# A change to a kernel

A Trainium2 kernel in raw Bass. Each change is traced through the code before it is run; then its result is given, and at the end why.

## The inputs

The reference program's inputs, by name, type and shape:

~~~text
L0_attn_x: float32 [2, 2048, 128]
L0_attn_Wdt: float32 [128, 128]
L0_attn_bdt: float32 [128]
L0_attn_WB: float32 [16, 128]
L0_attn_WC: float32 [16, 128]
L0_attn_A_log: float32 [128, 16]
L0_attn_Dp: float32 [128]
L0_ffn_router_w: float32 [64, 128]
L0_ffn_correction_bias: float32 [64]
L0_ffn_up_w: float32 [64, 128, 64]
L0_ffn_down_w: float32 [64, 64, 128]
L0_ffn_shared_up_w: float32 [128, 256]
L0_ffn_shared_down_w: float32 [256, 128]
~~~

## The kernel

This version passes the check below. Parts that the changes do not touch are left out, as marked.

~~~python
from contextlib import ExitStack
import numpy as np
import concourse.bass as bass
from concourse import mybir
F32 = mybir.dt.float32
F32R = mybir.dt.float32r
BF16 = mybir.dt.bfloat16
I32 = mybir.dt.int32
ALU = mybir.AluOpType
ACT = mybir.ActivationFunctionType
AX = mybir.AxisListType
P = 128
LOG1P = [0.999999970540657, -0.49999501516787703, 0.33319271342517287, -0.24844369892616386,
         0.19111431081225275, -0.13674769707020493, 0.07836166803754308, -0.029588507405152252,
         0.005253457800249444]
NORM_LIMIT = 20.0
SAFE_SQUARE = NORM_LIMIT * NORM_LIMIT * 0.99
DT_MID, DT_HALF = (0.1 + 0.001) / 2, (0.1 - 0.001) / 2
def layer_program(nc, x_in, wdt_in, bdt_in, wb_in, wc_in, alog_in, dp_in, rw_in, cbias_in,
                  up_in, down_in, sup_in, sdown_in, out):
    BATCH, SEQ, D = x_in.shape
    N = wb_in.shape[0]
    E, _, I = up_in.shape
    SH = sup_in.shape[1]
    T = BATCH * SEQ
    CT = 512
    NCH = T // CT
    CPB = SEQ // CT
    KB = CT // P
    PAIRS = E // 2
    SHP = SH // P
    SLOTS = PAIRS + SHP
    QUARTERS = 4
    G, TOPG = 8, 4
    EG = E // G
    x_flat = x_in.rearrange("b l d -> (b l) d")
    out_flat = out.rearrange("b l d -> (b l) d")
    def x_chunk(c):
        return x_flat[bass.ds(c * CT, CT), :].rearrange("(k p) d -> p k d", p=P)
    def out_chunk(c):
        return out_flat[bass.ds(c * CT, CT), :].rearrange("(k p) d -> p k d", p=P)
    def col(v):
        return v.rearrange("(p a) -> p a", a=1)
    with ExitStack() as ctx:
        def sb(name, shape, dt=F32):
            return ctx.enter_context(nc.sbuf_tensor(name, shape, dt))
        def sem(name):
            return ctx.enter_context(nc.semaphore(name))
        up_hi, up_lo = sb("up_hi", [P, E * I], F32R), sb("up_lo", [P, E * I], F32R)
# ... lines 50 to 52 left out
        proj_hi, proj_lo = sb("proj_hi", [P, 3, P], F32R), sb("proj_lo", [P, 3, P], F32R)
        onehot_e = sb("onehot_e", [P, E, I], F32R)
        onehot_bc = sb("onehot_bc", [P, 2 * N], F32R)
        ident = sb("ident", [P, P])
        a16 = sb("a16", [P, N])
        dtbias, dtmid = sb("dtbias", [P, 1]), sb("dtmid", [P, 1])
        bdt, dp = sb("bdt", [P, 1]), sb("dp", [P, 1])
        keep = sb("keep", [P, NCH])
        cbias = sb("cbias", [P, E])
        halves = sb("halves", [P, KB])
        dt_all, dtx_all, rest = sb("dt_all", [P, T]), sb("dtx_all", [P, T]), sb("rest", [P, T])
# ... lines 64 to 70 left out
        zt, wexp, poly, zpos = sb("zt", [P, CT]), sb("wexp", [P, CT]), sb("poly", [P, CT]), sb("zpos", [P, CT])
# ... lines 72 to 86 left out
        prod, yacc = sb("prod", [P, 2, CT]), sb("yacc", [P, CT])
        ot, xr, res = sb("ot", [P, CT]), sb("xr", [P, KB, D]), sb("res", [P, KB, D])
        gmax = sb("gmax", [P, NCH])
        gm1, gmt, flag = sb("gm1", [P, 1]), sb("gmt", [1, 1]), sb("flag", [1, 1], I32)
        colb = sb("colb", [P, 2, P], F32R)
        ones = relu[:, 0, 0:P]
        bcs, hs, da = (relu[:, 1, o:o + 2 * w].rearrange("p (b n) -> p b n", b=2)
                       for o, w in ((0, 2 * N), (128, N), (192, N)))
        junk, ss, nrm, scl = sb("junk", [P, 2, N]), sb("ss", [P, 2]), sb("nrm", [P, 2]), sb("scl", [P, 2])
        up_raw = rest
        small = dt_all[:, 0:3 * P].rearrange("p (a k) -> p a k", a=3)
        sup_raw = dt_all[:, 3 * P:3 * P + SH]
        alog = dt_all[:, 1024:1024 + N]
        th = dt_all[:, 1088:1088 + N]
        ea = dt_all[:, 1152:1152 + N]
        ident_r = dtx_all[:, 0:P]
        oh64 = dtx_all[:, P:P + E]
        smallt = dtx_all[:, 512:512 + 3 * P]
        def bank(name):
            return ctx.enter_context(nc.psum_tensor(name, [P, CT], F32))
        U = [bank("U0"), bank("U1")]
        CB = bank("CB")
        DN = bank("DN")
        BB, BCC = bank("BB"), bank("BCC")
        GR = bank("GR")
        M = bank("M")
        w_small, w_late, w_sdown = sem("w_small"), sem("w_late"), sem("w_sdown")
        w_up = [sem(f"w_up{q}") for q in range(QUARTERS)]
        w_down = [sem(f"w_down{q}") for q in range(QUARTERS)]
        const_ready, pool_init = sem("const_ready"), sem("pool_init")
        wt_ready, proj_ready, up_high, up_split, act_init, dve_init = (
            sem("wt_ready"), sem("proj_ready"), sem("up_high"), sem("up_split"), sem("act_init"), sem("dve_init"))
# ... lines 119 to 122 left out
        z_done, z_copied, sp_ready, th_ready, dt_ready, dtx_ready = (
            sem("z_done"), sem("z_copied"), sem("sp_ready"), sem("th_ready"),
            sem("dt_ready"), sem("dtx_ready"))
        bc_done, bchi_ready, bclo_ready = sem("bc_done"), sem("bchi_ready"), sem("bclo_ready")
        lg_done, lg_copied, lgt_done, sig_exp = sem("lg_done"), sem("lg_copied"), sem("lgt_done"), sem("sig_exp")
        poly_added, poly_scaled = sem("poly_added"), sem("poly_scaled")
        sig_one, sig_ready, sfc_ready = sem("sig_one"), sem("sig_ready"), sem("sfc_ready")
        cc_ready, ct_done, chi_ready, clo_ready = sem("cc_ready"), sem("ct_done"), sem("chi_ready"), sem("clo_ready")
        up_done, relu_done, sq_done, cb_done, mul_done, down_done = (
            sem("up_done"), sem("relu_done"), sem("sq_done"), sem("cb_done"), sem("mul_done"), sem("down_done"))
        tanh_done, exp_done, bb_done, bcc_done, db_done, scan_done = (
            sem("tanh_done"), sem("exp_done"), sem("bb_done"), sem("bcc_done"), sem("db_done"), sem("scan_done"))
        ym_done, yacc_done, carry_done, gram_done = (
            sem("ym_done"), sem("yacc_done"), sem("carry_done"), sem("gram_done"))
        dn_copied = sem("dn_copied")
        ot_ready, ot_done, res_ready, diag_done, gmax_done = (
            sem("ot_ready"), sem("ot_done"), sem("res_ready"), sem("diag_done"), sem("gmax_done"))
        g_end, flag_ready = sem("g_end"), sem("flag_ready")
        ot_begun = sem("ot_begun")
        passed = sem("passed")
        s_step_dve = sem("s_step_dve")
        s_col, s_bc, s_exp, s_ss, s_norm, s_sqrt, s_ot, s_otd, s_res, s_store, s_xr = (
            sem("s_col"), sem("s_bc"), sem("s_exp"), sem("s_ss"), sem("s_norm"),
            sem("s_sqrt"), sem("s_ot"), sem("s_otd"), sem("s_res"), sem("s_store"), sem("s_xr"))
        def wait(eng, s, value):
            if not isinstance(value, int) or value > 0:
                eng.wait_ge(s, value)
        def alone(eng):
            eng.sem_inc(passed, 1)
        def act_at(slot):
            return zt[:, :] if slot == SLOTS - 1 else act[:, slot % 3, :]
        def sl(c):
            return bass.ds(c * CT, CT)
        def par(c):
            return bass.ds((c % 2) * CT, CT)
        STEPS = len(LOG1P) - 1
        DVE_PREP = 22
        POOL_PREP = 2
        class Chain:
            def __init__(self, eng, s, base):
                self.eng, self.s, self.base, self.n = eng, s, base, 0
            def then(self, ins):
                ins.then_inc(self.s, 1)
                self.n += 1
            def wait(self, by_itself=False):
                wait(self.eng, self.s, self.base + self.n)
                if by_itself:
                    alone(self.eng)
        block = ctx.enter_context(nc.Block())
        @block.sync
        def _(sp):
            sp.dma_start(xs[:, :, :], x_chunk(0)).then_inc(x_loaded, 16)
            for r in range(P // (2 * N)):
                sp.dma_start(small[2 * N * r:2 * N * r + N, 1, :], wb_in).then_inc(w_small, 16)
                sp.dma_start(small[2 * N * r + N:2 * N * (r + 1), 1, :], wc_in).then_inc(w_small, 16)
            sp.dma_start(small[:, 0, :], wdt_in).then_inc(w_small, 16)
            for r in range(P // E):
                sp.dma_start(small[E * r:E * (r + 1), 2, :], rw_in).then_inc(w_small, 16)
            sp.dma_start(alog, alog_in).then_inc(w_late, 16)
            sp.dma_start(bdt[:, :], col(bdt_in)).then_inc(w_late, 16)
            sp.dma_start(dp[:, :], col(dp_in)).then_inc(w_late, 16)
            sp.dma_start(cbias[:, :], cbias_in.rearrange("(a e) -> a e", a=1).broadcast_to([P, E])).then_inc(w_late, 16)
            sp.dma_start(sup_raw, sup_in).then_inc(w_late, 16)
            for q in range(QUARTERS):
                e0, e1 = q * E // QUARTERS, (q + 1) * E // QUARTERS
                sp.dma_start(up_raw[:, e0 * I:e1 * I].rearrange("p (e i) -> p e i", i=I),
                             up_in[e0:e1].rearrange("e h i -> h e i")).then_inc(w_up[q], 16)
                sp.dma_start(down[:, e0 // 2:e1 // 2, :],
                             down_in[e0:e1].rearrange("(j e) i h -> (e i) j h", e=2)).then_inc(w_down[q], 16)
            sp.dma_start(sdown[:, :, :], sdown_in.rearrange("(j p) h -> p j h", p=P)).then_inc(w_sdown, 16)
            def transfers(c, first, last):
                if not first:
                    sp.dma_start(xr[:, :, :], x_chunk(c - 1)).then_inc(xr_loaded, 16)
                if not last:
                    wait(sp, xn_ready, c + 1)
                    alone(sp)
                    sp.dma_start(xs[:, :, :], x_chunk(c + 1)).then_inc(x_loaded, 16)
                if not first:
                    wait(sp, res_ready, c)
                    alone(sp)
                    sp.dma_start(out_chunk(c - 1), res[:, :, :]).then_inc(stored, 16)
                    sp.wait_ge(stored, 16 * c)
                    alone(sp)
            transfers(0, True, False)
            with sp.Fori(1, NCH - 1) as c:
                transfers(c, False, False)
            transfers(NCH - 1, False, True)
            transfers(NCH, False, True)
            sp.wait_ge(flag_ready, 1)
            safe = sp.value_load(flag[0:1, 0:1])
            with sp.If(safe == 0):
                with sp.Fori(0, NCH) as c:
                    sp.dma_start(xr[:, :, :], x_chunk(c)).then_inc(s_xr, 16)
                    sp.wait_ge(s_res, c + 1)
                    alone(sp)
                    sp.dma_start(out_chunk(c), res[:, :, :]).then_inc(s_store, 16)
                    sp.wait_ge(s_store, 16 * (c + 1))
                    alone(sp)
        @block.gpsimd
        def _(pool):
            g = nc.gpsimd
            n_init = [0]
            def init(ins):
                ins.then_inc(pool_init, 1)
                n_init[0] += 1
                pool.wait_ge(pool_init, n_init[0])
# ... lines 229 to 240 left out
            g.memset(gmt[:, :], 0.0).then_inc(const_ready, 1)
            def prep(pc, slot):
                chain = chains["p"]
                if slot == 1:
                    pool.wait_ge(var_ready, pc + 1)
                    alone(pool)
                    chain.then(g.tensor_scalar(vare[:, :], mv[:, :, 1], 1e-5, None, ALU.add))
                    chain.wait(True)
                    g.tensor_tensor(rstd[:, :], vare[:, :], halves[:, :], ALU.pow).then_inc(rstd_ready, 1)
                if slot == 7:
                    pool.wait_ge(xlo_ready, pc + 1)
                    pool.wait_ge(xhi_ready, pc + 1)
                    alone(pool)
                    chain.then(g.tensor_tensor(xt[:, :], x_hi[:, par(pc)].bitcast(F32),
                                               x_lo[:, par(pc)].bitcast(F32), ALU.add))
                k, odd = divmod(slot - 11, 2)
                if 0 <= k < STEPS and not odd:
                    pool.wait_ge(poly_added, pc * STEPS + k + 1)
                    g.tensor_tensor(poly[:, :], poly[:, :], wexp[:, :], ALU.mult).then_inc(poly_scaled, 1)
                if slot == 11 + 2 * STEPS:
                    pool.wait_ge(poly_scaled, (pc + 1) * STEPS)
                    g.tensor_tensor(poly[:, :], poly[:, :], zpos[:, :], ALU.add).then_inc(sp_ready, 1)
                if slot == 17:
                    pool.wait_ge(sig_ready, pc + 1)
                    alone(pool)
                    g.tensor_tensor(sfc[:, :, :], sig[:, :, :], cbias[:, :].unsqueeze(1).broadcast_to([P, KB, E]),
                                    ALU.add).then_inc(sfc_ready, 1)
                if slot == 30:
                    pool.wait_ge(dt_ready, pc + 1)
                    alone(pool)
                    if isinstance(pc, int) and pc == 0:
                        pool.wait_ge(up_split, 1)
                    g.tensor_tensor(rest[:, sl(pc)], xt[:, :], dp[:, 0:1].broadcast_to([P, CT]), ALU.mult)
                    g.tensor_tensor(dtx_all[:, sl(pc)], dt_all[:, sl(pc)], xt[:, :], ALU.mult).then_inc(dtx_ready, 1)
            def split_up(q):
                cols = slice(q * E * I // QUARTERS, (q + 1) * E * I // QUARTERS)
                pool.wait_ge(up_high, q + 1)
                g.tensor_tensor(up_lo[:, cols], up_raw[:, cols], up_hi[:, cols].bitcast(F32),
                                ALU.subtract).then_inc(up_split, 1)
            def out_begin(c):
                wait(pool, yacc_done, (c + 1) * (N - 1))
                alone(pool)
                g.tensor_tensor(ot[:, :], rest[:, sl(c)], yacc[:, :], ALU.add).then_inc(ot_begun, 1)
            def out_end(c):
                pool.wait_ge(dn_copied, c + 1)
                pool.wait_ge(ot_begun, c + 1)
                alone(pool)
                g.tensor_tensor(rest[:, sl(c)], rest[:, sl(c)], zt[:, :], ALU.add)
                g.tensor_tensor(ot[:, :], ot[:, :], zt[:, :], ALU.add).then_inc(ot_ready, 1)
            def main(c, slot):
                if slot % 2 == 0 and 2 <= slot <= 2 * N:
                    n = slot // 2 - 1
                    pool.wait_ge(scan_done, c * N + n + 1)
                    alone(pool)
                    nxt = NCH - 1 if isinstance(c, int) and c == NCH - 1 else c + 1
                    g.tensor_tensor(carry[:, n:n + 1], h[:, n % 2, CT - 1:CT], keep[:, bass.ds(nxt, 1)],
                                    ALU.mult).then_inc(carry_done, 1)
                    if n:
                        pool.wait_ge(ym_done, c * N + n + 1)
                        wait(pool, yacc_done, c * (N - 1) + n - 1)
                        g.tensor_tensor(yacc[:, :], yacc[:, :], prod[:, n % 2, :], ALU.add).then_inc(yacc_done, 1)
            chains = {}
            def chunk(c, first, last):
                if not last:
                    chains["p"] = Chain(pool, pool_prep, (c + 1) * POOL_PREP)
                for slot in range(SLOTS):
                    if slot == 0 and not first:
                        out_begin(c - 1)
                    if first and slot in (2, 6, 10):
                        split_up(1 + (slot - 2) // 4)
                    if slot == 3 and not first:
                        out_end(c - 1)
                    main(c, slot)
                    if not last:
                        prep(c + 1, slot)
                assert last or chains["p"].n == POOL_PREP, chains["p"].n
            chains["p"] = Chain(pool, pool_prep, 0)
            for slot in range(SLOTS):
                if slot == 28:
                    split_up(0)
                if slot == 17:
                    pool.wait_ge(w_late, 5 * 16)
                prep(0, slot)
            chunk(0, True, False)
            with pool.Fori(1, NCH - 1) as c:
                chunk(c, False, False)
            chunk(NCH - 1, False, True)
            out_begin(NCH - 1)
            out_end(NCH - 1)
        @block.scalar
        def _(act_e):
            a = nc.scalar
            def late():
              act_e.wait_ge(w_late, 5 * 16)
              a.activation(th, alog, ACT.Tanh, scale=0.1).then_inc(act_init, 1)
              act_e.wait_ge(act_init, 1)
              a.activation(ea, th, ACT.Exp, scale=10.0).then_inc(act_init, 1)
              a.activation(sup_hi[:, :], sup_raw, ACT.Copy).then_inc(act_init, 1)
            act_e.wait_ge(wt_ready, 3)
            a.activation(proj_hi[:, :, :].rearrange("p a k -> p (a k)"), M[:, 0:3 * P], ACT.Copy).then_inc(proj_ready, 1)
            def prep(pc, slot):
                if slot == 6:
                    act_e.wait_ge(xt_done, pc + 1)
                    alone(act_e)
                    a.activation(x_hi[:, par(pc)], M[:, :], ACT.Copy).then_inc(xhi_ready, 1)
                if slot == 11:
                    act_e.wait_ge(lg_done, pc + 1)
                    a.activation(logit[:, :], M[:, :], ACT.Copy).then_inc(lg_copied, 1)
                if slot == 13:
                    act_e.wait_ge(lgt_done, pc + 1)
                    a.activation(sig[:, :, :].rearrange("p k e -> p (k e)"), M[:, 0:KB * E], ACT.Exp,
                                 scale=-1.0).then_inc(sig_exp, 1)
                    act_e.wait_ge(sig_exp, pc + 1)
                    alone(act_e)
                    a.activation(sig[:, :, :], sig[:, :, :], ACT.Copy, bias=1.0).then_inc(sig_one, 1)
                if slot == 9:
                    act_e.wait_ge(z_done, pc + 1)
                    wait(act_e, sp_ready, pc)
                    if not isinstance(pc, int) or pc > 1:
                        act_e.wait_ge(ot_ready, pc - 1)
                    a.activation(zt[:, :], M[:, :], ACT.Identity, bias=bdt[:, 0:1]).then_inc(z_copied, 1)
                    act_e.wait_ge(z_copied, pc + 1)
                    a.activation(wexp[:, :], zt[:, :], ACT.Abs).then_inc(act_prep, 1)
                if slot == 10:
                    a.activation(zpos[:, :], zt[:, :], ACT.Relu)
                    act_e.wait_ge(act_prep, 2 * pc + 1)
                    a.activation(wexp[:, :], wexp[:, :], ACT.Exp, scale=-1.0).then_inc(act_prep, 1)
                    act_e.wait_ge(act_prep, 2 * pc + 2)
                    alone(act_e)
                    if not isinstance(pc, int) or pc > 1:
                        act_e.wait_ge(gmax_done, pc - 1)
                    a.activation(poly[:, :], wexp[:, :], ACT.Copy, scale=LOG1P[-1], bias=LOG1P[-2]).then_inc(poly_added, 1)
                k, odd = divmod(slot - 12, 2)
                if 0 <= k < STEPS - 1 and not odd:
                    act_e.wait_ge(poly_scaled, pc * STEPS + k + 1)
                    a.activation(poly[:, :], poly[:, :], ACT.Copy, bias=LOG1P[STEPS - 2 - k]).then_inc(poly_added, 1)
                if slot == 16:
                    act_e.wait_ge(bc_done, pc + 1)
                    alone(act_e)
                    a.activation(bc_all[:, sl(pc)], M[:, :], ACT.Copy).then_inc(bchi_ready, 1)
                if slot == 28:
                    act_e.wait_ge(sp_ready, pc + 1)
                    a.activation(zt[:, :], poly[:, :], ACT.Tanh, scale=0.5 / DT_HALF,
                                 bias=dtbias[:, 0:1]).then_inc(th_ready, 1)
                if slot == 29:
                    act_e.wait_ge(th_ready, pc + 1)
                    alone(act_e)
                    a.activation(dt_all[:, sl(pc)], zt[:, :], ACT.Identity, scale=2.0 * DT_HALF,
                                 bias=dtmid[:, 0:1]).then_inc(dt_ready, 1)
                if slot == 32:
                    act_e.wait_ge(ct_done, pc + 1)
                    alone(act_e)
                    a.activation(comb[:, par(pc)], M[:, :], ACT.Copy).then_inc(chi_ready, 1)
            def main(c, slot):
                s = c * SLOTS + slot
                n = slot // 2
                act_e.wait_ge(up_done, s + 1)
                wait(act_e, sq_done, s - 1)
                a.activation(relu[:, slot % 2, :], U[slot % 2][:, :], ACT.Relu).then_inc(relu_done, 1)
                if n < N and slot % 2 == 0:
                    wait(act_e, scan_done, c * N + n - 1)
                    alone(act_e)
                    a.activation(decay[:, n % 2, :], dt_all[:, sl(c)], ACT.Tanh, scale=a16[:, n:n + 1]).then_inc(tanh_done, 1)
                if n < N and slot % 2 == 1:
                    act_e.wait_ge(tanh_done, c * N + n + 1)
                    a.activation(decay[:, n % 2, :], decay[:, n % 2, :], ACT.Exp, scale=16.0).then_inc(exp_done, 1)
                act_e.wait_ge(relu_done, s + 1)
                if slot < PAIRS:
                    wait(act_e, mul_done, c * PAIRS + slot - 1)
                    dst = sq[:, slot % 2, :]
                else:
                    act_e.wait_ge(down_done, s - 2)
                    if slot == SLOTS - 1:
                        act_e.wait_ge(dt_ready, c + 1)
                    dst = act_at(slot)
                a.activation(dst, relu[:, slot % 2, :], ACT.Square).then_inc(sq_done, 1)
            def dn_copy(c):
                act_e.wait_ge(down_done, (c + 1) * SLOTS)
                a.activation(zt[:, :], DN[:, :], ACT.Copy).then_inc(dn_copied, 1)
            def split_up(q):
                cols = slice(q * E * I // QUARTERS, (q + 1) * E * I // QUARTERS)
                act_e.wait_ge(w_up[q], 16)
                a.activation(up_hi[:, cols], up_raw[:, cols], ACT.Copy).then_inc(up_high, 1)
            def chunk(c, first, last):
                for slot in range(SLOTS):
                    if slot == 3 and not first:
                        dn_copy(c - 1)
                    if slot == 0:
                        act_e.wait_ge(dt_ready, c + 1)
                    main(c, slot)
                    if not last:
                        prep(c + 1, slot)
            for slot in range(SLOTS):
                if slot == 7:
                    late()
                if slot in (14, 18, 22, 26):
                    split_up((slot - 14) // 4)
                if slot == 28:
                    act_e.wait_ge(dve_init, 4)
                prep(0, slot)
            chunk(0, True, False)
            with act_e.Fori(1, NCH - 1) as c:
                chunk(c, False, False)
            chunk(NCH - 1, False, True)
            dn_copy(NCH - 1)
            act_e.wait_ge(flag_ready, 1)
            safe = act_e.value_load(flag[0:1, 0:1])
            with act_e.If(safe == 0):
                with act_e.Fori(0, SEQ) as t:
                    for b in range(2):
                        i = a.activation(da[:, b, :], a16[:, :], ACT.Tanh, scale=dt_all[:, bass.ds(t + b * SEQ, 1)])
                    i.then_inc(s_exp, 1)
                    act_e.wait_ge(s_exp, 2 * t + 1)
                    a.activation(da[:, :, :], da[:, :, :], ACT.Exp, scale=16.0).then_inc(s_exp, 1)
                    act_e.wait_ge(s_norm, t + 1)
                    a.activation(nrm[:, :], M[:, 64:66], ACT.Sqrt).then_inc(s_sqrt, 1)
        @block.vector
        def _(dve):
            v = nc.vector
            v.memset(dtbias[:, :], -0.5 * DT_MID / DT_HALF).then_inc(dve_init, 1)
            v.memset(dtmid[:, :], DT_MID).then_inc(dve_init, 1)
            dve.wait_ge(const_ready, 1)
            v.tensor_copy(onehot_bc[:, :], oh64[:, 0:2 * N])
            def constants(slot):
                if slot == 2:
                    dve.wait_ge(proj_ready, 1)
                    v.tensor_tensor(proj_lo[:, :, :].rearrange("p a k -> p (a k)"), M[:, 0:3 * P],
                                    proj_hi[:, :, :].rearrange("p a k -> p (a k)").bitcast(F32),
                                    ALU.subtract).then_inc(proj_ready, 1)
                if slot == 8:
                    dve.wait_ge(act_init, 3)
                    v.tensor_scalar(a16[:, :], ea, -1.0 / 16, None, ALU.mult).then_inc(dve_init, 1)
                    v.tensor_tensor(sup_lo[:, :], sup_raw, sup_hi[:, :].bitcast(F32), ALU.subtract)
                if slot == 14:
                    v.tensor_copy(onehot_e[:, :, :], oh64.unsqueeze(2).broadcast_to([P, E, I])).then_inc(dve_init, 1)
            def dup(t, n):
                return t.unsqueeze(2).broadcast_to([P, KB * G, n])
            RECIP_AT = {14: [0], 15: [1, 2], 16: [3]}
            def prep(pc, slot):
                ch = chains["v"]
                def op(f, *args, **kw):
                    ch.wait(f in (v.max, v.match_replace))
                    ch.then(f(*args, **kw))
                if slot == -0.5:
# ... lines 485 to 487 left out
                    ch.then(i)
                    ch.wait(True)
                    for k in range(KB):
                        i = v.bn_aggr(mv[:, k, :], stats[:, k, :])
# ... lines 492 to 499 left out
                if slot == 7:
                    dve.wait_ge(xhi_ready, pc + 1)
                    v.tensor_tensor(x_lo[:, par(pc)], M[:, :], x_hi[:, par(pc)].bitcast(F32),
                                    ALU.subtract).then_inc(xlo_ready, 1)
                if slot == 17:
                    dve.wait_ge(bchi_ready, pc + 1)
                    v.tensor_tensor(bc_all[E:P, sl(pc)], M[E:P, :], bc_all[E:P, sl(pc)].bitcast(F32),
                                    ALU.subtract).then_inc(bclo_ready, 1)
                for k in RECIP_AT.get(slot, []):
                    if k == 0:
# ... lines 510 to 533 left out
                if slot == 21:
                    ch.wait(True)
                    for k in range(KB):
                        i = v.max(gtop[:, k, :], g1a[:, k * G:(k + 1) * G])
# ... lines 538 to 540 left out
                if slot == 22:
                    ch.wait(True)
                    for k in range(KB):
                        groups = slice(k * G, (k + 1) * G)
# ... lines 545 to 554 left out
                if slot in (24, 25):
                    ch.wait(True)
                    for k in range(KB // 2) if slot == 24 else range(KB // 2, KB):
                        i = v.max(top8[:, k, :], masked[:, k, :])
                    ch.then(i)
                if slot in (25.5, 26.5):
                    ch.wait(True)
                    for k in range(KB // 2) if slot == 25.5 else range(KB // 2, KB):
                        i = v.match_replace(out=picked[:, k, :], in_to_replace=top8[:, k, :],
# ... lines 564 to 582 left out
                if slot == 33:
                    dve.wait_ge(chi_ready, pc + 1)
                    v.tensor_tensor(comb[E:P, par(pc)], M[E:P, :], comb[E:P, par(pc)].bitcast(F32),
                                    ALU.subtract).then_inc(clo_ready, 1)
            def mul(c, slot):
                s = c * SLOTS + slot
                m = c * PAIRS + slot
                dve.wait_ge(sq_done, s + 1)
                dve.wait_ge(cb_done, m + 1)
                wait(dve, down_done, s - 2)
                v.tensor_tensor(act_at(slot), sq[:, slot % 2, :], CB[:, :], ALU.mult).then_inc(mul_done, 1)
            def ymul(c, n):
                dve.wait_ge(scan_done, c * N + n + 1)
                dve.wait_ge(bcc_done, c * N + n + 1)
                if n == 0:
                    wait(dve, ot_begun, c)
                    dst = yacc[:, :]
                else:
                    wait(dve, yacc_done, c * (N - 1) + n - 2)
                    dst = prod[:, n % 2, :]
                v.tensor_tensor(dst, h[:, n % 2, :], BCC[:, :], ALU.mult).then_inc(ym_done, 1)
            diag = poly[:, :].rearrange("p (k t) -> p k t", k=KB)
            def norms(c, part):
                if part == 0:
                    dve.wait_ge(gram_done, (c + 1) * N)
                    v.tensor_tensor(diag, GR[:, :].rearrange("p (k t) -> p k t", k=KB),
                                    ident[:, :].unsqueeze(1).broadcast_to([P, KB, P]), ALU.mult).then_inc(diag_done, 1)
                else:
                    dve.wait_ge(diag_done, c + 1)
                    v.tensor_reduce(gmax[:, bass.ds(c, 1)], diag, axis=AX.XY, op=ALU.max).then_inc(gmax_done, 1)
            def result(c):
                dve.wait_ge(ot_done, c + 1)
                dve.wait_ge(xr_loaded, 16 * (c + 1))
                v.tensor_tensor(res[:, :, :], M[:, :].rearrange("p (k d) -> p k d", k=KB), xr[:, :, :],
                                ALU.add).then_inc(res_ready, 1)
            chains = {}
            def chunk(c, first, last):
                if not last:
                    chains["v"] = Chain(dve, dve_prep, (c + 1) * DVE_PREP)
                for slot in range(SLOTS):
                    n = slot // 2
                    if slot == 0:
                        dve.wait_ge(dtx_ready, c + 1)
                    if 1 <= slot <= PAIRS:
                        mul(c, slot - 1)
                    if slot % 2 == 0 and 1 <= n <= N:
                        ymul(c, n - 1)
                    if slot == 0 and not first:
                        norms(c - 1, 0)
                    if not last:
                        prep(c + 1, slot - 0.5)
                    if slot == 5 and not first:
                        result(c - 1)
                    if slot % 2 == 0 and n < N:
                        dve.wait_ge(bb_done, c * N + n + 1)
                        wait(dve, scan_done, c * N + n)
                        v.tensor_tensor(db[:, :], dtx_all[:, sl(c)], BB[:, :], ALU.mult).then_inc(db_done, 1)
                    if slot == 9 and not first:
                        norms(c - 1, 1)
                    if slot % 2 == 1 and n < N:
                        dve.wait_ge(db_done, c * N + n + 1)
                        dve.wait_ge(exp_done, c * N + n + 1)
                        wait(dve, gram_done, c * N + n - 1)
                        wait(dve, carry_done, c * N + max(n - 1, 0))
                        initial = 0.0 if first else carry[:, n:n + 1]
                        v.tensor_tensor_scan(h[:, n % 2, :], decay[:, n % 2, :], db[:, :], initial,
                                             ALU.mult, ALU.add).then_inc(scan_done, 1)
                    if not last:
                        prep(c + 1, slot)
                assert last or chains["v"].n == DVE_PREP, chains["v"].n
            chains["v"] = Chain(dve, dve_prep, 0)
            for slot in range(SLOTS):
                prep(0, slot - 0.5)
                constants(slot)
                prep(0, slot)
            chunk(0, True, False)
            with dve.Fori(1, NCH - 1) as c:
                chunk(c, False, False)
            chunk(NCH - 1, False, True)
            norms(NCH - 1, 0)
            norms(NCH - 1, 1)
            result(NCH - 1)
            dve.wait_ge(gmax_done, NCH)
            v.tensor_reduce(gm1[:, :], gmax[:, :], axis=AX.X, op=ALU.max).then_inc(g_end, 1)
            dve.wait_ge(g_end, 2)
            v.tensor_reduce(gmt[:, :], GR[0:1, 0:P], axis=AX.X, op=ALU.max).then_inc(g_end, 1)
            dve.wait_ge(g_end, 3)
            v.tensor_scalar(flag[:, :], gmt[:, :], SAFE_SQUARE, None, ALU.is_lt).then_inc(flag_ready, 1)
            dve.wait_ge(flag_ready, 1)
            safe = dve.value_load(flag[0:1, 0:1])
            with dve.If(safe == 0):
                v.memset(ones[:, :], 1.0)
                v.memset(hs[:, :, :], 0.0).then_inc(s_step_dve, 1)
                STEP = 11
                with dve.Fori(0, SEQ) as t:
                    cnt = [0]
                    def link(ins):
                        ins.then_inc(s_step_dve, 1)
                        cnt[0] += 1
                    def linked():
                        dve.wait_ge(s_step_dve, t * STEP + cnt[0] + 1)
# ... lines 684 to 717 left out
                with dve.Fori(0, NCH) as c:
                    v.tensor_tensor(ot[:, :], rest[:, sl(c)], dt_all[:, sl(c)], ALU.add).then_inc(s_ot, 1)
                    dve.wait_ge(s_otd, c + 1)
                    dve.wait_ge(s_xr, 16 * (c + 1))
                    v.tensor_tensor(res[:, :, :], M[:, :].rearrange("p (k d) -> p k d", k=KB), xr[:, :, :],
                                    ALU.add).then_inc(s_res, 1)
        @block.tensor
        def _(pe):
            mm = nc.tensor.matmul
            def three(dst, hi, lo, cols, start=True, stop=True):
                mm(dst, hi, x_hi[:, cols], start=start, stop=False)
                mm(dst, hi, x_lo[:, cols], start=False, stop=False)
                return mm(dst, lo, x_hi[:, cols], start=False, stop=stop)
            def transposes(src):
                for k in range(KB):
                    i = nc.tensor.transpose(M[:, k * P:(k + 1) * P], src(k), ident[:, :])
                return i
            pe.wait_ge(const_ready, 1)
            pe.wait_ge(w_small, 16 * (2 * (P // (2 * N)) + 1 + P // E))
            for k in range(3):
                nc.tensor.transpose(M[:, k * P:(k + 1) * P], small[:, k, :], ident[:, :]).then_inc(wt_ready, 1)
            def prep(pc, slot):
                if slot == 6:
                    pe.wait_ge(xn_ready, pc + 1)
                    if not isinstance(pc, int) or pc > 1:
                        pe.wait_ge(res_ready, pc - 1)
                    transposes(lambda k: xn[:, k, :]).then_inc(xt_done, 1)
                if slot == 8:
                    pe.wait_ge(xlo_ready, pc + 1)
                    three(M[:, :], proj_hi[:, 0, :], proj_lo[:, 0, :], par(pc)).then_inc(z_done, 1)
                if slot == 10:
                    pe.wait_ge(z_copied, pc + 1)
                    three(M[:, :], proj_hi[:, 2, :], proj_lo[:, 2, :], par(pc)).then_inc(lg_done, 1)
                if slot == 12:
                    pe.wait_ge(lg_copied, pc + 1)
                    alone(pe)
                    for k in range(KB):
                        i = nc.tensor.transpose(M[:, k * E:(k + 1) * E], logit[0:E, k * P:(k + 1) * P], ident[0:E, 0:E])
                    i.then_inc(lgt_done, 1)
                if slot == 15:
                    pe.wait_ge(sig_exp, pc + 1)
                    three(M[:, :], proj_hi[:, 1, :], proj_lo[:, 1, :], par(pc)).then_inc(bc_done, 1)
                if slot == 32:
                    pe.wait_ge(cc_ready, pc + 1)
                    transposes(lambda k: cc[:, k, :, :].rearrange("p r e -> p (r e)")).then_inc(ct_done, 1)
            def down_mm(c, slot):
                s = c * SLOTS + slot
                if slot < PAIRS:
                    pe.wait_ge(mul_done, c * PAIRS + slot + 1)
                    w, a = down[:, slot, :], act_at(slot)
                else:
                    pe.wait_ge(sq_done, s + 1)
                    w, a = sdown[:, slot - PAIRS, :], act_at(slot)
                mm(DN[:, :], w, a, start=slot == 0, stop=slot == SLOTS - 1).then_inc(down_done, 1)
            def cb_mm(c, slot):
                wait(pe, mul_done, c * PAIRS + slot)
                mm(CB[:, :], onehot_e[:, 2 * slot:2 * slot + 2, :].rearrange("p e i -> p (e i)"),
                   comb[:, par(c)], start=True, stop=True).then_inc(cb_done, 1)
            def gram(c, n):
                pe.wait_ge(scan_done, c * N + n + 1)
                if n == 0:
                    wait(pe, diag_done, c)
                pe.wait_ge(ym_done, c * N + n + 1)
                top = h[:, n % 2, :].bitcast(BF16).rearrange("p (t two) -> p t two", two=2)
                for k in range(KB):
                    hb = top[:, k * P:(k + 1) * P, 1]
                    i = mm(GR[:, k * P:(k + 1) * P], hb, hb, start=n == 0 and k == 0,
                           stop=n == N - 1 and k == KB - 1, skip_group_check=True)
                i.then_inc(gram_done, 1)
            def chunk(c, first, last):
                for slot in range(SLOTS):
                    s = c * SLOTS + slot
                    n = slot // 2
                    if slot == 0:
                        pe.wait_ge(xlo_ready, c + 1)
                    if first and slot % (PAIRS // QUARTERS) == 0 and slot < PAIRS:
                        pe.wait_ge(up_split, slot // (PAIRS // QUARTERS) + 1)
                    wait(pe, relu_done, s - 1)
                    w = slice(slot * P, (slot + 1) * P)
                    if slot < PAIRS:
                        three(U[slot % 2][:, :], up_hi[:, w], up_lo[:, w], par(c)).then_inc(up_done, 1)
                    else:
                        w = slice((slot - PAIRS) * P, (slot - PAIRS + 1) * P)
                        three(U[slot % 2][:, :], sup_hi[:, w], sup_lo[:, w], par(c)).then_inc(up_done, 1)
                    if 1 <= slot <= PAIRS:
                        if slot == 1:
                            pe.wait_ge(clo_ready, c + 1)
                        cb_mm(c, slot - 1)
                    if 3 < slot:
                        if first and (slot - 3) % (PAIRS // QUARTERS) == 0 and slot - 3 < PAIRS:
                            pe.wait_ge(w_down[(slot - 3) // (PAIRS // QUARTERS)], 16)
                        down_mm(c, slot - 3)
                    elif slot < 3 and not first:
                        down_mm(c - 1, SLOTS - 3 + slot)
                    if slot % 2 == 0 and n < N:
                        wait(pe, db_done, c * N + n)
                        mm(BB[:, :], onehot_bc[:, n:n + 1].broadcast_to([P, P]), bc_all[:, sl(c)],
                           start=True, stop=True).then_inc(bb_done, 1)
                    if slot % 2 == 1 and n < N:
                        wait(pe, ym_done, c * N + n)
                        mm(BCC[:, :], onehot_bc[:, N + n:N + n + 1].broadcast_to([P, P]), bc_all[:, sl(c)],
                           start=True, stop=True).then_inc(bcc_done, 1)
                    if slot % 2 == 1 and 1 <= n <= N:
                        gram(c, n - 1)
                    if slot == 3:
                        if first:
                            pe.wait_ge(w_down[0], 16)
                        wait(pe, dn_copied, c)
                        down_mm(c, 0)
                    if slot == 5 and not first:
                        out_mm(c - 1)
                    if not last:
                        prep(c + 1, slot)
            def out_mm(c):
                pe.wait_ge(ot_ready, c + 1)
                if isinstance(c, int) and c == NCH - 1:
                    pe.wait_ge(res_ready, c)
                else:
                    pe.wait_ge(clo_ready, c + 2)
                transposes(lambda k: ot[:, k * P:(k + 1) * P]).then_inc(ot_done, 1)
            pe.wait_ge(proj_ready, 2)
            for slot in range(SLOTS):
                prep(0, slot)
# ... lines 841 to 849 left out
            pe.wait_ge(g_end, 1)
            mm(GR[0:1, 0:P], gm1[:, 0:1], ident[:, :], start=True, stop=True).then_inc(g_end, 1)
            pe.wait_ge(flag_ready, 1)
            pe.wait_ge(res_ready, NCH)
            safe = pe.value_load(flag[0:1, 0:1])
            with pe.If(safe == 0):
                with pe.Fori(0, SEQ) as t:
# ... lines 857 to 860 left out
                    pe.wait_ge(s_ss, t + 1)
                    mm(M[:, 64:66], ones[:, :], ss[:, :], start=True, stop=True).then_inc(s_norm, 1)
                with pe.Fori(0, NCH) as c:
                    pe.wait_ge(s_ot, c + 1)
                    transposes(lambda k: ot[:, k * P:(k + 1) * P]).then_inc(s_otd, 1)
_INS = ['L0_attn_x', 'L0_attn_Wdt', 'L0_attn_bdt', 'L0_attn_WB', 'L0_attn_WC', 'L0_attn_A_log', 'L0_attn_Dp',
        'L0_ffn_router_w', 'L0_ffn_correction_bias', 'L0_ffn_up_w', 'L0_ffn_down_w', 'L0_ffn_shared_up_w',
        'L0_ffn_shared_down_w']
def kernel(**inputs):
# ... lines 870 to 873 left out
    for name in _INS:
        a = np.ascontiguousarray(inputs[name])
        arrays[f"in_{name}"] = a
        args.append(nc.dram_tensor(f"in_{name}", a.shape, mybir.dt.from_np(a.dtype), kind="ExternalInput").ap())
    out = nc.dram_tensor("out_0", arrays["in_L0_attn_x"].shape, F32, kind="ExternalOutput").ap()
# ... lines 879 to 882 left out
~~~

## The check

Each version is built for the chip and then run in the instruction-level simulator with its race detector on. The run must end, and the outputs must be finite and agree with the reference within bounds. A version can fail by a data race, a semaphore race, a deadlock, NaN or inf, wrong values, a read of memory that it has not written, or a refusal by the build. The simulator fills memory that was never written with NaN and refuses most reads of bytes that still belong to an earlier tile. The race detector takes semaphore waits and drains, with what follows from them, as order. Queue order serves between TensorE's matmuls and transposes, except in the row-tile case below; on another engine it does not order a compute instruction's write after an earlier compute instruction's read, whatever the distance. It also counts as data races, when nothing orders them, two engines on one PSUM bank and 32-partition quadrant, reads included; two matmuls from different row tiles of one tiling mode into one bank and quadrant; and two Pool instructions in which different Q7 cores both read or both write the same 16 partitions, the cores being counted from each operand's start partition. A wait on an engine's compute instruction covers its earlier compute instructions. Most reads of SBUF or PSUM bytes last written under another tensor's name are refused, padding included.

## Change 1, to the kernel above

~~~diff
--- before.py
+++ after.py
@@ -93,15 +93,19 @@
         bcs, hs, da = (relu[:, 1, o:o + 2 * w].rearrange("p (b n) -> p b n", b=2)
                        for o, w in ((0, 2 * N), (128, N), (192, N)))
         junk, ss, nrm, scl = sb("junk", [P, 2, N]), sb("ss", [P, 2]), sb("nrm", [P, 2]), sb("scl", [P, 2])
+        PARTS = [(0, 1, P), (1, P // (2 * N), 2 * N), (2, P // E, E)]
+        def proj_part(t, k, reps, width):
+            return t[:, k, :].rearrange("p (r w) -> p r w", r=reps)
+        def transposed(k, reps, width):
+            start = (0, P, P + 2 * N)[k]
+            return M[:, start:start + width].unsqueeze(1).broadcast_to([P, reps, width])
         up_raw = rest
-        small = dt_all[:, 0:3 * P].rearrange("p (a k) -> p a k", a=3)
+        small = dt_all[:, 0:2 * P].rearrange("p (a k) -> p a k", a=2)
         sup_raw = dt_all[:, 3 * P:3 * P + SH]
         alog = dt_all[:, 1024:1024 + N]
         th = dt_all[:, 1088:1088 + N]
         ea = dt_all[:, 1152:1152 + N]
-        ident_r = dtx_all[:, 0:P]
         oh64 = dtx_all[:, P:P + E]
-        smallt = dtx_all[:, 512:512 + 3 * P]
         def bank(name):
             return ctx.enter_context(nc.psum_tensor(name, [P, CT], F32))
         U = [bank("U0"), bank("U1")]
@@ -134,7 +138,7 @@
             sem("tanh_done"), sem("exp_done"), sem("bb_done"), sem("bcc_done"), sem("db_done"), sem("scan_done"))
         ym_done, yacc_done, carry_done, gram_done = (
             sem("ym_done"), sem("yacc_done"), sem("carry_done"), sem("gram_done"))
-        dn_copied = sem("dn_copied")
+        dn_copied, rest_done = sem("dn_copied"), sem("rest_done")
         ot_ready, ot_done, res_ready, diag_done, gmax_done = (
             sem("ot_ready"), sem("ot_done"), sem("res_ready"), sem("diag_done"), sem("gmax_done"))
         g_end, flag_ready = sem("g_end"), sem("flag_ready")
@@ -172,17 +176,10 @@
         @block.sync
         def _(sp):
             sp.dma_start(xs[:, :, :], x_chunk(0)).then_inc(x_loaded, 16)
-            for r in range(P // (2 * N)):
-                sp.dma_start(small[2 * N * r:2 * N * r + N, 1, :], wb_in).then_inc(w_small, 16)
-                sp.dma_start(small[2 * N * r + N:2 * N * (r + 1), 1, :], wc_in).then_inc(w_small, 16)
             sp.dma_start(small[:, 0, :], wdt_in).then_inc(w_small, 16)
-            for r in range(P // E):
-                sp.dma_start(small[E * r:E * (r + 1), 2, :], rw_in).then_inc(w_small, 16)
-            sp.dma_start(alog, alog_in).then_inc(w_late, 16)
-            sp.dma_start(bdt[:, :], col(bdt_in)).then_inc(w_late, 16)
-            sp.dma_start(dp[:, :], col(dp_in)).then_inc(w_late, 16)
-            sp.dma_start(cbias[:, :], cbias_in.rearrange("(a e) -> a e", a=1).broadcast_to([P, E])).then_inc(w_late, 16)
-            sp.dma_start(sup_raw, sup_in).then_inc(w_late, 16)
+            sp.dma_start(small[0:N, 1, :], wb_in).then_inc(w_small, 16)
+            sp.dma_start(small[N:2 * N, 1, :], wc_in).then_inc(w_small, 16)
+            sp.dma_start(small[2 * N:2 * N + E, 1, :], rw_in).then_inc(w_small, 16)
             for q in range(QUARTERS):
                 e0, e1 = q * E // QUARTERS, (q + 1) * E // QUARTERS
                 sp.dma_start(up_raw[:, e0 * I:e1 * I].rearrange("p (e i) -> p e i", i=I),
@@ -281,12 +278,13 @@
                 wait(pool, yacc_done, (c + 1) * (N - 1))
                 alone(pool)
                 g.tensor_tensor(ot[:, :], rest[:, sl(c)], yacc[:, :], ALU.add).then_inc(ot_begun, 1)
-            def out_end(c):
+            def out_end(c, last=False):
                 pool.wait_ge(dn_copied, c + 1)
                 pool.wait_ge(ot_begun, c + 1)
                 alone(pool)
-                g.tensor_tensor(rest[:, sl(c)], rest[:, sl(c)], zt[:, :], ALU.add)
-                g.tensor_tensor(ot[:, :], ot[:, :], zt[:, :], ALU.add).then_inc(ot_ready, 1)
+                if not last:
+                    g.tensor_tensor(ot[:, :], ot[:, :], zt[:, :], ALU.add).then_inc(ot_ready, 1)
+                g.tensor_tensor(rest[:, sl(c)], rest[:, sl(c)], zt[:, :], ALU.add).then_inc(rest_done, 1)
             def main(c, slot):
                 if slot % 2 == 0 and 2 <= slot <= 2 * N:
                     n = slot // 2 - 1
@@ -316,8 +314,6 @@
                 assert last or chains["p"].n == POOL_PREP, chains["p"].n
             chains["p"] = Chain(pool, pool_prep, 0)
             for slot in range(SLOTS):
-                if slot == 28:
-                    split_up(0)
                 if slot == 17:
                     pool.wait_ge(w_late, 5 * 16)
                 prep(0, slot)
@@ -326,18 +322,25 @@
                 chunk(c, False, False)
             chunk(NCH - 1, False, True)
             out_begin(NCH - 1)
-            out_end(NCH - 1)
+            out_end(NCH - 1, True)
         @block.scalar
         def _(act_e):
             a = nc.scalar
+            act_e.dma_start(alog, alog_in).then_inc(w_late, 16)
+            act_e.dma_start(sup_raw, sup_in).then_inc(w_late, 16)
+            act_e.dma_start(bdt[:, :], col(bdt_in)).then_inc(w_late, 16)
+            act_e.dma_start(dp[:, :], col(dp_in)).then_inc(w_late, 16)
+            act_e.dma_start(cbias[:, :], cbias_in.rearrange("(a e) -> a e", a=1).broadcast_to([P, E])).then_inc(w_late, 16)
             def late():
               act_e.wait_ge(w_late, 5 * 16)
               a.activation(th, alog, ACT.Tanh, scale=0.1).then_inc(act_init, 1)
               act_e.wait_ge(act_init, 1)
               a.activation(ea, th, ACT.Exp, scale=10.0).then_inc(act_init, 1)
               a.activation(sup_hi[:, :], sup_raw, ACT.Copy).then_inc(act_init, 1)
-            act_e.wait_ge(wt_ready, 3)
-            a.activation(proj_hi[:, :, :].rearrange("p a k -> p (a k)"), M[:, 0:3 * P], ACT.Copy).then_inc(proj_ready, 1)
+            act_e.wait_ge(wt_ready, 2)
+            for part in PARTS:
+                i = a.activation(proj_part(proj_hi, *part), transposed(*part), ACT.Copy)
+            i.then_inc(proj_ready, 1)
             def prep(pc, slot):
                 if slot == 6:
                     act_e.wait_ge(xt_done, pc + 1)
@@ -357,7 +360,7 @@
                     act_e.wait_ge(z_done, pc + 1)
                     wait(act_e, sp_ready, pc)
                     if not isinstance(pc, int) or pc > 1:
-                        act_e.wait_ge(ot_ready, pc - 1)
+                        act_e.wait_ge(rest_done, pc - 1)
                     a.activation(zt[:, :], M[:, :], ACT.Identity, bias=bdt[:, 0:1]).then_inc(z_copied, 1)
                     act_e.wait_ge(z_copied, pc + 1)
                     a.activation(wexp[:, :], zt[:, :], ACT.Abs).then_inc(act_prep, 1)
@@ -433,8 +436,8 @@
             for slot in range(SLOTS):
                 if slot == 7:
                     late()
-                if slot in (14, 18, 22, 26):
-                    split_up((slot - 14) // 4)
+                if slot in (12, 18, 22, 26):
+                    split_up((12, 18, 22, 26).index(slot))
                 if slot == 28:
                     act_e.wait_ge(dve_init, 4)
                 prep(0, slot)
@@ -462,16 +465,22 @@
             dve.wait_ge(const_ready, 1)
             v.tensor_copy(onehot_bc[:, :], oh64[:, 0:2 * N])
             def constants(slot):
-                if slot == 2:
+                if slot == 3:
                     dve.wait_ge(proj_ready, 1)
-                    v.tensor_tensor(proj_lo[:, :, :].rearrange("p a k -> p (a k)"), M[:, 0:3 * P],
-                                    proj_hi[:, :, :].rearrange("p a k -> p (a k)").bitcast(F32),
-                                    ALU.subtract).then_inc(proj_ready, 1)
+                    for part in PARTS:
+                        i = v.tensor_tensor(proj_part(proj_lo, *part), transposed(*part),
+                                            proj_part(proj_hi.bitcast(F32), *part), ALU.subtract)
+                    i.then_inc(proj_ready, 1)
                 if slot == 8:
                     dve.wait_ge(act_init, 3)
                     v.tensor_scalar(a16[:, :], ea, -1.0 / 16, None, ALU.mult).then_inc(dve_init, 1)
                     v.tensor_tensor(sup_lo[:, :], sup_raw, sup_hi[:, :].bitcast(F32), ALU.subtract)
-                if slot == 14:
+                if slot == 12:
+                    dve.wait_ge(up_high, 1)
+                    split = slice(0, E * I // QUARTERS)
+                    v.tensor_tensor(up_lo[:, split], up_raw[:, split], up_hi[:, split].bitcast(F32),
+                                    ALU.subtract).then_inc(up_split, 1)
+                if slot == 7:
                     v.tensor_copy(onehot_e[:, :, :], oh64.unsqueeze(2).broadcast_to([P, E, I])).then_inc(dve_init, 1)
             def dup(t, n):
                 return t.unsqueeze(2).broadcast_to([P, KB * G, n])
@@ -653,16 +662,20 @@
             chains["v"] = Chain(dve, dve_prep, 0)
             for slot in range(SLOTS):
                 prep(0, slot - 0.5)
+                prep(0, slot)
                 constants(slot)
-                prep(0, slot)
             chunk(0, True, False)
             with dve.Fori(1, NCH - 1) as c:
                 chunk(c, False, False)
             chunk(NCH - 1, False, True)
             norms(NCH - 1, 0)
             norms(NCH - 1, 1)
+            dve.wait_ge(down_done, NCH * SLOTS)
+            dve.wait_ge(ot_begun, NCH)
+            v.tensor_tensor(ot[:, :], ot[:, :], DN[:, :], ALU.add).then_inc(ot_ready, 1)
             result(NCH - 1)
             dve.wait_ge(gmax_done, NCH)
+            dve.wait_ge(rest_done, NCH)
             v.tensor_reduce(gm1[:, :], gmax[:, :], axis=AX.X, op=ALU.max).then_inc(g_end, 1)
             dve.wait_ge(g_end, 2)
             v.tensor_reduce(gmt[:, :], GR[0:1, 0:P], axis=AX.X, op=ALU.max).then_inc(g_end, 1)
@@ -733,9 +746,10 @@
                     i = nc.tensor.transpose(M[:, k * P:(k + 1) * P], src(k), ident[:, :])
                 return i
             pe.wait_ge(const_ready, 1)
-            pe.wait_ge(w_small, 16 * (2 * (P // (2 * N)) + 1 + P // E))
-            for k in range(3):
-                nc.tensor.transpose(M[:, k * P:(k + 1) * P], small[:, k, :], ident[:, :]).then_inc(wt_ready, 1)
+            pe.wait_ge(w_small, 16 * 4)
+            nc.tensor.transpose(M[:, 0:P], small[:, 0, :], ident[:, :]).then_inc(wt_ready, 1)
+            rows = 2 * N + E
+            nc.tensor.transpose(M[:, P:P + rows], small[0:rows, 1, :], ident[0:rows, 0:rows]).then_inc(wt_ready, 1)
             def prep(pc, slot):
                 if slot == 6:
                     pe.wait_ge(xn_ready, pc + 1)
~~~

### Trace

1. Hunks in order.
- H1: `PARTS`, `proj_part`, `transposed` (broadcast reads of M); `small` shrinks to 2·P columns; `ident_r`, `smallt` removed.
- H2: new semaphore `rest_done`.
- H3: four `w_small` DMAs; the `w_late` DMAs leave SP.
- H4: `out_end` reorders its adds, skips `ot` when last, increments `rest_done`.
- H5: Pool `split_up(0)` removed.
- H6: `out_end(NCH-1, True)`; five `w_late` DMAs on ACT; `proj_hi` in three copies after `wt_ready`≥2.
- H7: the `zt` write waits on `rest_done`.
- H8: ACT `split_up(0)` at slot 12.
- H9: DVE `proj_lo` at slot 3, quarter-0 `up_lo` at slot 12, `onehot_e` at slot 7.
- H10: `constants` after `prep`; DVE adds DN into `ot` at the end and waits `rest_done`.
- H11: two start-up transposes.

2. Shapes. `SLOTS = PAIRS + SHP`, slots reach 33, `bc_all[E:P]` and the 64-column gaps at 1024/1088 fit E=64, N=16, PAIRS=32, SLOTS=34. `rows` = 96. `small[0:96,1,:]` is filled by wb (0:16), wc (16:32), rw (32:96), and only those rows are transposed. Four DMAs give 64 = `16 * 4`. M columns written: 0:128 and 128:224. `transposed` reads 0:128, 128:160 (×4) and 160:224 (×2), all written. The old layout was [wb wc]×4 and rw×2, the same values. The five `w_late` DMAs still total 80, with ACT an HWDGE queue. `ident_r` and `smallt` might be used in lines 229 to 240, which are left out.

3. Start-up use of M. ACT reads after `wt_ready`≥2, and the increment on the third copy covers the first two. DVE waits `proj_ready`≥1. PE waits `pe.wait_ge(proj_ready, 2)` before its next M write. Could a circular wait arise from moving to slot 3? DVE's earlier waits are on `rstd_ready`-type prep work from Pool, which needs no PE step; the order is acyclic. `proj_hi.bitcast(F32)` is called on the handle, where the old code called it on an AP. The Trainium skill does not say whether that is accepted, so it is a small build risk.

4. `dve_init`. Increments: 2 memsets, `onehot_e` (slot 7), `a16` (slot 8), total 4, and ACT waits for 4. `sup_lo` is issued after `a16` with no increment; earlier, the slot-14 increment covered it. Does anything now miss it?
- ACT writes `dt_all[:, sl(0)]` at slot 29, and `sup_raw` is columns 384:384+SH, overlapping 384:512. ACT slot 13 waits `lgt_done`, slot 16 waits `bc_done`; neither runs through DVE after slot 8. ACT slot 28 waits `sp_ready`≥1, from Pool slot 27. Pool slot 17 waited `sig_ready`≥1, which follows the DVE reciprocals at slots 14 to 16 (increment line left out, 510 to 533). Those come after `sup_lo` in DVE, and a wait covers earlier instructions, so the edge holds if `sig_ready` is DVE's.
- PE reads `sup_lo` at slot 32 of chunk 0, after `clo_ready`≥1 (DVE slot 33), which closes it.
- `oh64` (`dtx_all` 128:192) is read at slot 7, overwritten by Pool slot 30 after `dt_ready`, which follows `dve_init`≥4. Ordered.

5. Quarter-0 split on DVE. ACT increments `up_high` at 12, 18, 22, 26, all from one engine. DVE slot 12 waits `up_high`≥1. ACT reaches slot 12 after `lg_done`, `z_done`, `xlo_ready` (DVE slot 7) and `late()` at slot 7; DVE has passed these, no cycle. Pool slot 30 waits `up_split`≥1 before writing `rest[:, 0:512]`, inside quarter 0 (0:1024 for I=64). `up_split` now has two incrementing engines. Can Pool's increments meet the value-1 waits? Pool's first is in chunk 0 slot 2, after its own wait for 1, so DVE's is always first. PE's wait at chunk 0 slot 0 for 1 could be reached late, but value 1 is always DVE's increment.

6. `out_end` on Pool, trips c=0..NCH-2. Old order: rest+=zt, then ot+=zt with `ot_ready`. New order: ot with `ot_ready`, rest with `rest_done`. Both read `zt`; who writes `zt` next? ACT `prep(pc, 9)` in chunk pc-1 waits `rest_done`≥pc-1: for pc=2 that is `out_end(0)`, issued in chunk 1 slot 3. Correct, and it covers both adds.

7. Other `zt` writers after `out_end(c-1)` in chunk c: slot 28 Tanh of prep(c+1) follows slot 9 on ACT, so it inherits the wait. In the last chunk no prep runs. There ACT writes `zt` at slot SLOTS-1 (`act_at`), with waits `down_done`, `dt_ready`≥c+1, `relu_done`, `up_done`≥s+1. Is Pool's rest add in `out_end(NCH-2)` ordered before it? Previously `ot_ready`≥NCH-1, waited by PE `out_mm(NCH-2)` at slot 5, covered both Pool reads, and `up_done` carried that to ACT. Now `ot_ready` covers only the first. Another path is needed: Pool `main` at later slots increments `carry_done` and `yacc_done` after `out_end`. DVE scan at n waits `carry_done`≥c·N+n-1; n=3 (slot 7) needs carry n=1, issued at Pool slot 4, after `out_end` at slot 3. ACT slot 2n waits `scan_done`≥c·N+n-1; n=5 needs scan 3. So by slot 10 ACT is ordered after the rest add, and slot 33 is safe.

8. `out_mm` for `clo_ready`≥c+2 is unchanged. `rest[:, sl(c)]` is read by `out_begin(c)` and written after `ot_begun`≥c+1. The fallback reader on DVE is now behind `rest_done`≥NCH; count is NCH-1 plus the last, NCH.

9. Tail on DVE: waits `down_done`≥NCH·SLOTS and `ot_begun`≥NCH, then `v.tensor_tensor(ot, ot, DN, add)`. One PSUM input is legal. `ot_ready` has NCH-1 Pool increments then this one; is it ordered after them? `ot_begun`≥NCH comes from `out_begin(NCH-1)`, later on Pool than `out_end(NCH-2)`. Ordered, and the `ot` write of `out_begin` is covered.

10. Bank DN in the tail. ACT runs `dn_copy(NCH - 1)`: `act_e.wait_ge(down_done, (c + 1) * SLOTS)` = NCH·SLOTS, then reads `DN[:, :]` on all 128 partitions. DVE reads `DN[:, :]` on the same trigger. Does anything order the two reads?
- DVE's waits: `down_done` comes from PE; the last `down_mm` waits on `sq_done`, which precedes `dn_copy`. `gram_done`, `diag_done` precede it too.
- `ot_begun`≥NCH: `out_begin` waits `yacc_done` only and runs before Pool waits `dn_copied`≥NCH.
- `rest_done`≥NCH does follow `dn_copied`, but DVE waits on it after the DN read and after `result`.
- Reverse direction: ACT waits on nothing from DVE's add before `dn_copy`.
- PE lines 841 to 849 are left out; `down_done` reaches its final count only as the trigger of the copy, so it cannot come after the copy.
Two engines thus touch one bank and all four quadrants unordered. The Trainium skill page "PSUM — Partial Sum Buffer" states that a ScalarE read with a VectorE read on one bank and quadrant collides, and the check counts reads.

11. Values otherwise: ot = rest + yacc + DN matches the old result, and no wait count is unreachable.

12. Weighing. The unordered ACT and DVE reads of DN at the end exist on every schedule, from printed lines. Earlier possibilities are the handle `bitcast` or a removed name at build (unsupported by printed lines) and the `sup_raw` edge resting on `sig_ready`, which would also be a data race. The version is expected to fail with a PSUM bank race on DN.

Verdict before the run: it fails with a data race (chance of passing: 6 in 100).

### Result

The version failed with a data race.

~~~text
PsumBankConflict: PSUM bank conflict (core 0): DVE READ(DN) and the earlier Activation READ(DN) both use PSUM bank 3, partitions 0-31, and nothing orders them: the earlier instruction is Activation instruction #983 and engine DVE is only synchronized with Activation instructions through #982.
Prior Instruction I-1968 : ACT Activation wait:S[down_done]>=272 out=[dt.float32@zt_set:[[512, 128], [1, 512]]] in=[dt.float32@DN_set:[[512, 128], [1, 512]], 0, 1, 0] func=ActivationFunctionType.Copy  update:S[dn_copied]++1
Current Instruction I-3572 : DVE TensorTensor wait:S[ot_begun]>=8 out=[dt.float32@ot_set:[[512, 128], [1, 512]]] in=[dt.float32@ot_set:[[512, 128], [1, 512]], dt.float32@DN_set:[[512, 128], [1, 512]]] op=AluOpType.add  update:S[ot_ready]++1
~~~

## Trying a fix

Step 10 found this fault: Activation #983 is the last `dn_copy`, waiting `down_done`>=272 (8·34), and DVE's added read of `DN` waits only on `ot_begun`>=8 besides. One side must wait; letting ACT wait for `ot_ready` keeps DVE's direct read of `DN`.

~~~diff
--- before.py
+++ after.py
@@ -446,4 +446,5 @@
                 chunk(c, False, False)
             chunk(NCH - 1, False, True)
+            act_e.wait_ge(ot_ready, NCH)
             dn_copy(NCH - 1)
             act_e.wait_ge(flag_ready, 1)
~~~

`ot_ready` reaches NCH only with DVE's add, so its `DN` read is finished before ACT reads the bank. The new risk is a cycle: DVE's add needs `down_done`, `ot_begun` and the norms, none of which needs the last copy; `rest_done` is awaited later. The count is NCH-1 from Pool plus one. Left-out PE lines and a fault hidden near the end remain small risks. Chance of passing: 91 in 100.

The patched version passed the check.

The pass confirms that the last copy now runs behind DVE's add and that no deadlock or further fault follows in the simulator; the patched version was not run on a chip. The patch cures the fault: the wait orders the two reads of `DN` on every schedule. It gives up the overlap of that copy, and of Pool's last `rest` add behind it, with DVE's add. No other printed place needs mending.

## Why change 1 failed

The check's rule decides: two engines on one PSUM bank and quadrant need an order, reads included; the Trainium skill page "PSUM — Partial Sum Buffer" agrees. Before the change no printed line of another engine read `DN`, and Pool took the data through `zt` after `dn_copied`. A chip would be harmed whenever the reads overlap: the page reports a collision error and mostly wrong read data.

The trace in hindsight. Step 10 decided it, and its finding holds: both readers, the shared trigger and the late `rest_done` wait. One remark there is too strong: it has `diag_done` precede the copy, but that is DVE's own increment and no printed line orders it before the copy. DVE's wait on it therefore orders nothing after the copy, and the conclusion stands.

The failing version built and ran to the tail, which settles step 3's `proj_hi.bitcast(F32)` doubt and step 2's doubt on `ident_r` and `smallt`.

Step 2 inferred E and N, and step 5 assumed I=64. Step 4 rested on the left-out `sig_ready` increment. The patched version keeps those `sup_raw` lines and the detector raised nothing, so that was no second fault in the simulator. Step 10 reasoned around left-out PE lines.

To carry over. When a change lets a second engine read a PSUM bank directly on the same producer semaphore as an existing reader, check that a wait, or a chain of waits, orders the two readers wherever they share a quadrant. A wait on the producer orders each read after the write, but does not by itself order one read against the other.
